# A change to a kernel

A Trainium2 kernel in raw Bass. Each change is traced through the code before it is run; then its result is given, and at the end why.

## The inputs

From the reference program:

~~~python
kernel_name = 'mk_prb_d1_jaxref_r4_c3cc49'
_drawn_inputs = setup_inputs
def setup_inputs(seed: int=0):
    np.random.seed(seed)
    _w = jnp.asarray
    def _L0_attn_setup():
        import jax, jax.numpy as jnp
        import numpy as np
        N_HEAD = 16
        N_EMBED = 512
        N_BLOCK = 512
        THETA = 10000.0
        def _rope_cos_sin(n_head, head_dim):
            freqs = THETA ** (-(jnp.arange(0, head_dim, 2, dtype=jnp.float32) / head_dim))
            t = jnp.arange(n_head, dtype=jnp.float32)
            ang = jnp.outer(t, freqs)
            return (jnp.cos(ang)[None, :, None, :], jnp.sin(ang)[None, :, None, :])
        def _apply_rope(x, cos, sin):
            B, H, T, hd = x.shape
            xp = x.reshape(B, H, T, hd // 2, 2)
            a, b = (xp[..., 0], xp[..., 1])
            out = jnp.stack([a * cos - b * sin, a * sin + b * cos], axis=-1)
            return out.reshape(B, H, T, hd)
        key = jax.random.key(seed)
        ks = jax.random.split(key, 5)
        E = N_EMBED
        x = jax.random.normal(ks[0], (2, 512, E), dtype=jnp.float32)
        s = 1.0 / np.sqrt(E)
        w_attn = jax.random.normal(ks[1], (E, 3 * E), dtype=jnp.float32) * s
        b_attn = jnp.zeros((3 * E,), dtype=jnp.float32)
        w_proj = jax.random.normal(ks[2], (E, E), dtype=jnp.float32) * s
        b_proj = jnp.zeros((E,), dtype=jnp.float32)
        return {'x': x, 'w_attn': w_attn, 'b_attn': b_attn, 'w_proj': w_proj, 'b_proj': b_proj}
    _L0_attn_in = _L0_attn_setup()
    def _L0_ffn_setup():
        import jax, jax.numpy as jnp
        import numpy as np
        TOP_K = 2
        key = jax.random.key(seed)
        k1, k2, k3, k4 = jax.random.split(key, 4)
        B, S, H, I, E = (2, 256, 512, 352, 8)
        hidden_states = jax.random.normal(k1, (B, S, H), dtype=jnp.float32)
        gate_w = jax.random.normal(k2, (E, H), dtype=jnp.float32) * (1.0 / np.sqrt(H))
        w1 = jax.random.normal(k3, (E, 2 * I, H), dtype=jnp.float32) * (1.0 / np.sqrt(H))
        w2 = jax.random.normal(k4, (E, H, I), dtype=jnp.float32) * (1.0 / np.sqrt(I))
        return {'hidden_states': hidden_states, 'gate_w': gate_w, 'w1': w1, 'w2': w2}
    _L0_ffn_in = _L0_ffn_setup()
    _d = {'L0_attn_x': _L0_attn_in['x'], 'L0_attn_w_attn': _L0_attn_in['w_attn'], 'L0_attn_b_attn': _L0_attn_in['b_attn'], 'L0_attn_w_proj': _L0_attn_in['w_proj'], 'L0_attn_b_proj': _L0_attn_in['b_proj'], 'L0_ffn_gate_w': _L0_ffn_in['gate_w'], 'L0_ffn_w1': _L0_ffn_in['w1'], 'L0_ffn_w2': _L0_ffn_in['w2']}
    _x0 = _d['L0_attn_x']
    _d['L0_attn_x'] = jax.random.normal(jax.random.fold_in(jax.random.key(seed), 1), (2, 1024, 512), dtype=_x0.dtype)
    del _x0
    return _d
def setup_inputs(seed=0):
    import zlib
    import numpy as np
    out = dict(_drawn_inputs(seed))
    spreads = {'L0_attn_b_attn': (0.0, 0.8), 'L0_attn_b_proj': (0.0, 0.1)}
    factors = {}
    for name, (base, spread) in spreads.items():
        noise = np.random.default_rng([zlib.crc32(name.encode()), seed]).standard_normal(out[name].shape)
        drawn = base * np.exp(spread * noise) if base else spread * noise
        out[name] = jnp.asarray(drawn.astype(out[name].dtype))
    for name, factor in factors.items():
        out[name] = (out[name] * factor).astype(out[name].dtype)
    return out
~~~

## The kernel

This version passes the check below. Parts that the changes do not touch are left out, as marked.

~~~python
import concourse.bass as bass
from concourse import mybir
from contextlib import ExitStack
F32 = mybir.dt.float32
F32R = mybir.dt.float32r
BF16 = mybir.dt.bfloat16
U32 = mybir.dt.uint32
I32 = mybir.dt.int32
ALU = mybir.AluOpType
ACT = mybir.ActivationFunctionType
AX = mybir.AxisListType
P = 128
B, S, D = 2, 1024, 512
T = B * S
H, HD = 16, 32
DK = D // P
CH = 512
NCH = T // CH
TPC = CH // P
NT = T // P
E, I, TOPK = 8, 352, 2
HG = P // HD
NG = H // HG
QK_TILES = 2 * NG
EPS = 1e-5
SCALE = float(D) ** -0.5
NEG = -3.0e38
# ... lines 28 to 32 left out
def as_f32(ap):
    return ap.bitcast(F32)
# ... lines 35 to 37 left out
    def sbuf(self, name, shape, dtype):
        return self.ctx.enter_context(self.nc.sbuf_tensor(name, shape, dtype))
    def psum(self, name, shape, dtype=F32):
        return self.ctx.enter_context(self.nc.psum_tensor(name, shape, dtype))
    def sem(self, name):
        return self.ctx.enter_context(self.nc.semaphore(name))
def project_qkv(nc, keep, scratch, x, w_attn, bias_qk, bias_qk_pair, bias_v, gate_t, rope_cos, rope_sin,
                rope_cos_col, rope_sin_col):
    ctx = ExitStack()
    with ctx:
# ... lines 48 to 53 left out
        turned = [keep["o_t"][:, i, :].rearrange("p (k n) -> p k n", n=D) for i in range(2)]
# ... lines 55 to 77 left out
        ident = m.sbuf("ident", [P, P], F32)
# ... lines 79 to 89 left out
        carrier = m.sbuf("carrier", [P, 1], F32)
# ... lines 91 to 94 left out
        RING = 6
# ... lines 96 to 139 left out
        def _(sp):
# ... lines 141 to 176 left out
        def _(pool):
# ... lines 178 to 188 left out
            for i, (lo, hi) in enumerate(parts[1:]):
                w = w_raw[:, :, lo:hi]
                pair = w.rearrange("p k (n two) -> p k n two", two=2)
# ... lines 192 to 210 left out
        def _(act):
# ... lines 212 to 223 left out
            for a in range(TPC // 2):
                nc.scalar.activation(xn[:, a, :], x_raw[:, a, 0:D], ACT.Identity, bias=shift[:, a:a + 1],
                                     scale=rstd[:, a:a + 1]).then_inc(xn_done, 1)
# ... lines 227 to 262 left out
        def _(dve):
# ... lines 264 to 268 left out
            def invert(lo, hi, number):
                r, v, t = rstd[:, lo:hi], mean_var[:, lo:hi, 1], newton[:, lo:hi]
                dve.wait_ge(root_done, number)
                link(nc.vector.reciprocal(r, root[:, lo:hi]))
                link(nc.vector.tensor_tensor(t, r, r, ALU.mult))
                link(nc.vector.scalar_tensor_tensor(t, v, EPS, t, ALU.add, ALU.mult))
                link(nc.vector.tensor_scalar(t, t, -0.5, 1.5, ALU.mult, ALU.add))
                nc.vector.tensor_tensor(r, r, t, ALU.mult).then_inc(rstd_done, 1)
                dve.wait_ge(rstd_done, number)
# ... lines 278 to 348 left out
            def chunk(c):
# ... lines 350 to 355 left out
                if first:
                    dve.wait_ge(whi_done, 2)
                    nc.vector.tensor_tensor(w_lo[:, :, 2 * D:3 * D], w_raw[:, :, 2 * D:3 * D], as_f32(w_hi[:, :, 2 * D:3 * D]),
                                            ALU.subtract).then_inc(wlo_done, 1)
                u = U_GATE
                dve.wait_ge(bank_full, c * USES + (u + 1))
                nc.vector.tensor_copy(logits_t[0:E, :], banks[u % RING][0:E, :]).then_inc(bank_free, 1)
                if first:
# ... lines 364 to 366 left out
                    nc.vector.tensor_tensor(bias_rot, bias_rot, bias_tmp, ALU.add).then_inc(bias_done, 1)
# ... lines 368 to 370 left out
                for a in range(TPC):
# ... lines 372 to 374 left out
                    nc.vector.tensor_tensor(st_v[:, a, :], banks[u % RING][:], bias_v_row[:], ALU.add).then_inc(v_ready, 1)
# ... lines 376 to 385 left out
                nc.vector.tensor_copy(logits[:], banks[u % RING][:].rearrange("p (a q) -> p a q", q=P)[:, :, 0:E]).then_inc(bank_free, 1)
                if first:
                    invert(TPC, NT, 2)
                for i in range(QK_TILES):
                    u = U_QK + i
                    dve.wait_ge(hi_done, c * HI + (DK + i + 1))
                    nc.vector.scalar_tensor_tensor(st_lo[:, i % STG, :], banks[u % RING][:], bias_rot[:, i:i + 1],
                                                   as_f32(st_hi[:, i % STG, :]), ALU.add, ALU.subtract).then_inc(st_ready, 1)
# ... lines 394 to 403 left out
        def _(pe):
# ... lines 405 to 407 left out
            def claim(c, u):
                if u >= RING:
                    sem, per, number = reads[u - RING]
                    pe.wait_ge(sem, c * per + (number + (QK_TILES if sem is st_ready else 0)))
                else:
                    pe.wait_ge(st_ready, c * QK_TILES + (QK_TILES - RING + u + 1))
# ... lines 414 to 422 left out
            with pe.Fori(0, NCH) as c:
# ... lines 424 to 447 left out
                for i in range(QK_TILES):
                    u = U_QK + i
                    if i % NG == 0:
                        pe.wait_ge(wqk_done, i // NG + 1)
# ... lines 452 to 455 left out
def route(nc, m, keep, count_banks):
# ... lines 457 to 459 left out
    before = m.sbuf("before", [P, P], BF16)
# ... lines 461 to 466 left out
    base = m.sbuf("base", [P, E], F32)
    place = m.sbuf("place", [P, NT, E], F32)
# ... lines 469 to 472 left out
    consts, pool_chain = m.sem("consts_r"), m.sem("pool_chain_r")
    chain, counted = m.sem("chain_r"), m.sem("counted")
    route_done = m.sem("route_done")
    def pool_part(pool):
        nc.gpsimd.iota(iota_rows[:], pattern=[[P, NT]], base=0, channel_multiplier=0,
                       allow_small_or_imprecise_dtypes=True).then_inc(consts, 1)
        nc.gpsimd.iota(iota_tile[:], pattern=[[1, SLOT_TILES]], base=0, channel_multiplier=0,
                       allow_small_or_imprecise_dtypes=True).then_inc(consts, 1)
        pool.wait_ge(consts, 2)
        nc.gpsimd.memset(ones[:], 1.0).then_inc(consts, 1)
        nc.gpsimd.memset(before[:], 0.0).then_inc(pool_chain, 1)
        pool.wait_ge(pool_chain, 1)
        nc.gpsimd.affine_select(out=before[:], in_=before[:], compare_op=ALU.is_ge, fill=1.0, base=0,
                                pattern=[[-1, P]], channel_multiplier=1).then_inc(consts, 1)
    def pe_part(pe):
        pe.wait_ge(consts, 4)
        rows = both[:].rearrange("p a e -> p (a e)")
        nc.tensor.matmul(rank_ps[:, 0:NT * E], before[:], rows, start=True, stop=True).then_inc(counted, 1)
        nc.tensor.matmul(total_ps[:, 0:NT * E], ones[:], rows, start=True, stop=True).then_inc(counted, 1)
    def dve_part(dve):
        n = [0]
        def link(ins):
            n[0] += 1
            ins.then_inc(chain, 1)
# ... lines 497 to 500 left out
        dve.wait_ge(consts, 4)
        dve.wait_ge(counted, 2)
        link(V.tensor_copy(prefix[0][:, NT // 2:, :], total_ps[:, 0:NT * E].rearrange("p (a e) -> p a e", e=E)))
        at, step = 0, 1
        while step < NT:
            now, then = prefix[1 - at], prefix[at]
            link(V.tensor_tensor(now[:, NT // 2:, :], then[:, NT // 2:, :], then[:, NT // 2 - step:NT // 2 - step + NT, :], ALU.add))
            at, step = 1 - at, 2 * step
# ... lines 509 to 524 left out
        V.tensor_copy(keep["slot"][:], slot_f[:])
# ... lines 526 to 529 left out
        V.tensor_copy(keep["tile_expert"][:], owner[:, 1, :]).then_inc(route_done, 1)
    return pool_part, pe_part, dve_part, route_done
def experts(nc, keep, scratch, x, b_proj, w1_t, w2_t, out):
    ctx = ExitStack()
    with ctx:
        m = Memory(nc, ctx)
        o_t, tile_expert = keep["o_t"], keep["tile_expert"]
# ... lines 537 to 540 left out
        ident = m.sbuf("ident3", [P, P], F32)
        RES = 4
        res = m.sbuf("res", [P, RES, D], F32)
        rows = m.sbuf("rows", [P, 2, D], F32)
# ... lines 545 to 550 left out
        carrier = m.sbuf("carrier_y", [P, 2], F32)
# ... lines 552 to 563 left out
        turned, turned_read = m.sem("rows_turned"), m.sem("rows_t_done")
# ... lines 565 to 571 left out
        def run_tiles(engine, tile, start=0):
# ... lines 573 to 583 left out
        def _(sp):
            def tile(i, r, half):
                if not early(i):
                    sp.wait_ge(turned, i - 1)
                sp.dma_start(rows[:, r:r + 1, :], in_rows[bass.ds(i, 1), :, 0:D].rearrange("a p d -> p a d")).then_inc(rows_in[r], 16)
            tile(0, 0, 0)
            tile(1, 1, 0)
            for a in range(NT + RES - 1):
                if a < NT:
                    sp.dma_start(res[:, a % RES, :], x_rows[a]).then_inc(res_in[a % RES], 16)
                if a >= RES - 1:
                    done = a - (RES - 1)
                    sp.wait_ge(res_done, done + 1)
                    sp.dma_start(acc_rows[done], o_t[:, :, done * P:(done + 1) * P]).then_inc(acc_started, 16)
            run_tiles(sp, tile, 2)
            sp.wait_ge(added, 16 * SLOT_TILES)
            for b in range(B):
                sp.dma_start(out[b], scratch["acc"][b * S:(b + 1) * S, :]).then_inc(stored, 16)
            sp.wait_ge(stored, 16 * B)
        @block.gpsimd
        def _(pool):
            nc.gpsimd.memset(ident[:], 0.0).then_inc(pool_chain, 1)
# ... lines 606 to 609 left out
            for a in range(NT):
                pool.wait_ge(res_in[a % RES], 16 * (a // RES + 1))
                nc.gpsimd.tensor_tensor(res[:, a % RES, :], res[:, a % RES, :], bp[:], ALU.add).then_inc(biased, 1)
            for e in range(E):
                pool.wait_ge(weights_in[e], 3 * 16)
                pool.sem_inc(expert_ready, 1)
            def load_tag(i, r):
                pool.dma_start(tag[:, r:r + 1, :], in_rows[bass.ds(i, 1), :, D:XW].rearrange("a p d -> p a d")).then_inc(tag_in[r], 16)
            def tile(i, r, half):
# ... lines 619 to 623 left out
                nc.gpsimd.tensor_tensor(carrier[:, r:r + 1], ident[:, 0:1], ident[:, 0:1], ALU.mult).then_inc(carried, 1)
                pool.indirect_dma_start(out=scratch["acc"], out_offset=bass.IndirectOffsetOnAxis(
                    ap=tag[:, r, 0:1].bitcast(U32), axis=0), in_=y[:, r, :], in_offset=None, compute_op=ALU.add).then_inc(added, 16)
# ... lines 627 to 633 left out
        def _(act):
            act.dma_start(bp[:], b_proj.partition_broadcast(P)).then_inc(bp_in, 16)
            def rows_to_sbuf(i, r):
                act.wait_ge(turned, i + 1)
                if not early(i):
                    act.wait_ge(gu_full, 2 * (i - 1))
                nc.scalar.copy(rows_t[r][:], turn_ps[:]).then_inc(turned_read, 1)
            def y_to_sbuf(i, r, half):
# ... lines 642 to 645 left out
                nc.scalar.activation(y[:, r, :], down[r][:], ACT.Copy, scale=tag[:, r, 1:2]).then_inc(y_read, 1)
# ... lines 647 to 667 left out
        def _(dve):
            for a in range(NT):
                dve.wait_ge(proj_full, a + 1)
                dve.wait_ge(biased, a + 1)
                nc.vector.tensor_tensor(o_t[:, :, a * P:(a + 1) * P], gu[a % 2][0][:].rearrange("p (g t) -> p g t", t=P),
                                        res[:, a % RES, :].rearrange("p (g t) -> p g t", t=P), ALU.add).then_inc(res_done, 1)
# ... lines 674 to 679 left out
            def tile(i, r, half):
# ... lines 681 to 686 left out
                nc.vector.tensor_tensor(hidden[r][:], gu[r][1][:, 0:I], gated[:], ALU.mult).then_inc(hidden_done, 1)
# ... lines 688 to 690 left out
        def _(pe):
            def turn_rows(i, r, half):
# ... lines 693 to 697 left out
                last.then_inc(turned, 1)
# ... lines 699 to 704 left out
            def turn_hidden(i, r):
# ... lines 706 to 708 left out
                for k, (at, n) in enumerate(I_TILES):
                    last = nc.tensor.transpose(hid_ps[0:n, k * P:(k + 1) * P], hidden[r][:, at:at + n], ident[:])
                last.then_inc(hid_turned, 1)
            def down_product(i, r, e):
# ... lines 713 to 715 left out
                for k, (at, n) in enumerate(I_TILES):
                    last = nc.tensor.matmul(down[r][:], hidden_t[r][0:n, k, :],
                                            w2[0:n, bass.ds(e, 1), k, :].rearrange("p o n -> p (o n)"),
                                            start=(k == 0), stop=(k == len(I_TILES) - 1))
                last.then_inc(y_full, 1)
            def expert_of(i):
                return pe.value_load(tile_expert[0:1, bass.ds(i, 1)], min_val=0, max_val=E - 1)
            def tile(i, r, half):
                if past(i, 2):
                    before = expert_of(i - 2)
                e = expert_of(i)
                if past(i, 2):
                    down_product(i - 2, r, before)
# ... lines 729 to 736 left out
                    turn_hidden(i - 1, 1 - r)
                if not (isinstance(i, int) and i == SLOT_TILES - 1):
                    turn_rows(i + 1, 1 - r, half if r == 0 else half + 1)
                up(i, r, e, 1)
            pe.wait_ge(ident_done, 1)
            for a in range(NT):
                if a >= 2:
                    pe.wait_ge(res_done, a - 1)
                if a == NT - 1:
                    turn_rows(0, 0, 0)
                for g in range(NG):
                    last = nc.tensor.matmul(gu[a % 2][0][:], o_t[:, g, a * P:(a + 1) * P], wp[:, g, :],
                                            start=(g == 0), stop=(g == NG - 1))
                last.then_inc(proj_full, 1)
            run_tiles(pe, tile)
            down_product(SLOT_TILES - 2, 1, expert_of(SLOT_TILES - 2))
            turn_hidden(SLOT_TILES - 1, 0)
            down_product(SLOT_TILES - 1, 0, expert_of(SLOT_TILES - 1))
def attend(nc, keep, scratch, w_proj):
    PAIR = 2
    PAIRS = HG // PAIR
    SETS = B * PAIRS
    ROUNDS = NG * SETS
# ... lines 760 to 807 stand in the diff
        mb = [m.psum(f"maxima{r}", [P, CH]) for r in range(RING)]
        scattered = m.sem("scattered")
        w_proj_in = m.sem("w_proj_in")
        numbered, weighted = m.sem("rows_numbered"), m.sem("rows_weighted")
        masked, v_ones = m.sem("probs_masked"), m.sem("v_ones")
# ... lines 813 to 896 stand in the diff
            nc.gpsimd.iota(keep["x_rows"][:, :, D].bitcast(U32), pattern=[[P, NT]], base=0, channel_multiplier=1).then_inc(numbered, 1)
            pool.wait_ge(numbered, 1)
            for t in (ident, ident16, mask_m, mask_t):
                nc.gpsimd.memset(t[:], 0.0).then_inc(blank, 1)
            pool.wait_ge(blank, 4)
# ... lines 902 to 908 stand in the diff
            pool.wait_ge(consts, 4)
            for i in range(SETS):
# ... lines 911 to 917 stand in the diff
                    pool.wait_ge(scattered, 16 * j * NT)
                nc.gpsimd.tensor_copy(keep["x_rows"][:, :, D + 1], keep["weight"][:, j, :]).then_inc(weighted, 1)
                pool.wait_ge(weighted, j + 1)
# ... lines 921 to 1120 stand in the diff
        "qk_hi": nc.dram_tensor("qk_hi", [2 * D, T], F32).ap(),
        "qk_lo": nc.dram_tensor("qk_lo", [2 * D, T], F32).ap(),
# ... lines 1123 to 1128 stand in the diff
        m = Memory(nc, ctx)
        keep = {
            "o_t": m.sbuf("o_t", [P, NG, T], F32),
            "w_proj": m.sbuf("w_proj", [P, NG, D], F32),
            "slot": m.sbuf("slot", [P, TOPK, NT], U32),
            "weight": m.sbuf("weight", [P, TOPK, NT], F32),
            "tile_expert": m.sbuf("tile_expert", [1, SLOT_TILES], I32),
        }
        with ExitStack() as until_attended:
            m = Memory(nc, until_attended)
            keep["x_rows"] = m.sbuf("x_rows", [P, NT, XW], F32)
            keep["mask"] = m.sbuf("mask", [P, TOPK, NT, E], F32)
            keep["both"] = m.sbuf("both", [P, NT, E], BF16)
            project_qkv(nc, keep, scratch, x, w_attn, bias_qk, bias_qk_pair, bias_v, gate_t, rope_cos, rope_sin,
                        rope_cos_col, rope_sin_col)
            attend(nc, keep, scratch, w_proj)
        experts(nc, keep, scratch, x, b_proj, w1_t, w2_t, out)
def kernel(L0_attn_x, L0_attn_w_attn, L0_attn_b_attn, L0_attn_w_proj, L0_attn_b_proj, L0_ffn_gate_w, L0_ffn_w1, L0_ffn_w2):
    import numpy as np
    import concourse.bacc as bacc
    from concourse.bass_utils import run_bass_kernel_spmd
    half = HD // 2
    freqs = np.float32(10000.0) ** (-(np.arange(0, HD, 2, dtype=np.float32) / np.float32(HD)))
# ... lines 1152 to 1158 left out
    pair = b_qk.reshape(-1, 2)[:, ::-1].reshape(-1)
    laid_out = {
        "x": L0_attn_x, "w_attn": L0_attn_w_attn, "bias_qk": columns(b_qk), "bias_qk_pair": columns(pair),
        "bias_v": b[2 * D:], "w_proj": L0_attn_w_proj, "b_proj": L0_attn_b_proj,
# ... lines 1163 to 1168 left out
    for name, value in laid_out.items():
        a = np.ascontiguousarray(value)
        arrays[f"in_{name}"] = a
        args.append(nc.dram_tensor(f"in_{name}", a.shape, mybir.dt.from_np(a.dtype), kind="ExternalInput").ap())
    args.append(nc.dram_tensor("out_0", (B, S, D), F32, kind="ExternalOutput").ap())
# ... lines 1174 to 1176 left out
~~~

## The check

Each version is built for the chip and then run in the instruction-level simulator with its race detector on. The run must end, and the outputs must be finite and agree with the reference within bounds. A version can fail by a data race, a semaphore race, a deadlock, NaN or inf, wrong values, a read of memory that it has not written, or a refusal by the build. The simulator fills memory that was never written with NaN and refuses most reads of bytes that still belong to an earlier tile.

## Change 1, to the kernel above

~~~diff
--- before.py
+++ after.py
@@ -760,48 +760,53 @@
     TQ = S // P
     NC = S // CH
     STACK = 3 * HD + 2
+    UNITS_AHEAD = 2
     steps = [(c, j) for c in range(NC) for j in range((c + 1) * TPC)]
     NS = len(steps)
-    units = [(h, i, c) for h in range(PAIR) for i in range(TQ) for c in range(i // TPC + 1)]
+    diagonals = [k for k, (c, j) in enumerate(steps) if j >= c * TPC]
+    units = [(h, t, c) for h in range(PAIR) for t in range(TQ) for c in range(t // TPC + 1)]
     NU = len(units)
-    PER = NU // NS
-    LEAD = 1
+    BATCH = 2
+    NB = NS // BATCH
+    PER = NU // NB
     RING = 3
-    TURN_STEP = 2
-    TURN_AT = TURN_STEP * PER
-    TURN_BANK = TURN_AT % RING
-    def place(u):
-        return u + (u >= TURN_AT)
-    def bank_at(at):
-        return 1 if at == NU else at % RING
-    def bank_before(at, turned):
-        back, bank = 0, bank_at(at)
-        while True:
-            at -= 1
-            if at < 0:
-                back, at = back + 1, NU
-            if bank_at(at) == bank and (turned or at != TURN_AT):
-                return back, at
+    PR = 2 * BATCH
+    TURN_BATCH = 1
+    STAGES = 4
+    SPANS = NG * B
+    PAGE = HG * S // P
+    places = [("unit", n, u) for n in range(UNITS_AHEAD - 1) for u in range(NU)]
+    for u in range(NU):
+        if u == NU // 2:
+            places.append(("turn", 0, 0))
+        places.append(("unit", UNITS_AHEAD - 1, u))
+    for n in range(ROUNDS):
+        for s in range(NB):
+            if s == TURN_BATCH and n + 1 < ROUNDS:
+                places.append(("turn", n + 1, 0))
+            if n + UNITS_AHEAD < ROUNDS:
+                places += [("unit", n + UNITS_AHEAD, u) for u in range(s * PER, (s + 1) * PER)]
+    place_of = {what: at for at, what in enumerate(places)}
     ctx = ExitStack()
     with ctx:
         m = Memory(nc, ctx)
         q_st = [m.sbuf(f"q_stack{i}", [P, PAIR, S], F32R) for i in range(SETS)]
         k_st = [m.sbuf(f"k_stack{i}", [P, PAIR, S], F32R) for i in range(SETS)]
         v_st = [m.sbuf(f"v_ones{i}", [P, TQ, PAIR, 2 * HD], F32) for i in range(SETS)]
-        PR = 4
         probs = m.sbuf("probs", [P, PR, PAIR, CH], F32)
-        o_raw = m.sbuf("o_raw", [P, NC, CH], F32)
-        sums = m.sbuf("sums", [P, NC, CH], F32)
-        inv = m.sbuf("inv", [P, NC, CH], F32)
+        stage = [m.sbuf(f"stage{i}", [P, CH], F32) for i in range(STAGES)]
+        totals = m.sbuf("totals", [P, PAGE], F32)
+        shares = m.sbuf("shares", [P, PAGE], F32)
+        share_rows = m.sbuf("share_rows", [P, S], F32)
         mx = [m.sbuf(f"mx{i}", [P, PAIR, TQ], F32) for i in range(2)]
         mx_far = m.sbuf("mx_far", [P, PAIR, TQ - TPC], F32)
+        masked_scores = [m.sbuf(f"masked_scores{r}", [P, CH], F32) for r in range(RING)]
         row_hi = m.sbuf("row_hi", [PAIR * TQ, P], F32R)
         row_lo = m.sbuf("row_lo", [PAIR * TQ, P], F32R)
         ident = m.sbuf("ident2", [P, P], F32)
         ident16 = m.sbuf("ident16", [P, P], BF16)
-        mask_m = m.sbuf("mask_m", [P, P], BF16)
+        mask_m = m.sbuf("mask_m", [P, CH], F32)
         mask_t = m.sbuf("mask_t", [P, P], BF16)
-        carrier = m.sbuf("carrier_p", [P, SETS * NS], F32)
         o_t = keep["o_t"]
         scores_t = [m.psum(f"scores_t{r}", [P, CH]) for r in range(RING)]
         o_acc = [m.psum(f"o_acc{c}", [P, CH]) for c in range(NC)]
@@ -813,84 +818,106 @@
         blank, consts, minus_ones = m.sem("blank"), m.sem("consts"), m.sem("minus_ones")
         loaded = [m.sem(f"stack_in{i}") for i in range(SETS)]
         row_in = m.sem("row_in")
-        m_full = m.sem("m_full")
-        m_free = m.sem("m_free")
-        mx_done, turned = m.sem("mx_done"), m.sem("mx_turned")
+        m_full, m_free = m.sem("m_full"), m.sem("m_free")
+        far_done, mx_done, turned = m.sem("mx_far_done"), m.sem("mx_done"), m.sem("mx_turned")
         row_hi_done, row_lo_done = m.sem("row_hi_done"), m.sem("row_lo_done")
         st_full = m.sem("st_full")
         exp_done = m.sem("exp_done")
         pv_done = m.sem("pv_done")
-        o_read = m.sem("o_read")
-        norm_done = m.sem("norm_done")
-        inv_done = m.sem("inv_done")
-        PIECES = 8
+        staged = m.sem("o_staged")
+        stage_out = [m.sem(f"stage_out{i}") for i in range(STAGES)]
+        totals_in, shares_done = m.sem("totals_in"), m.sem("shares_done")
+        shares_out, share_rows_in = m.sem("shares_out"), m.sem("share_rows_in")
+        scaled = m.sem("o_scaled")
         LOADS = 6 + PAIR
-        NORMS = NC * PIECES
+        OUTS = 2 * PAIR
         def stack_rows(name):
             return scratch[name].rearrange("(r h d) t -> r d h t", r=2, d=HD)
         v_rows = scratch["v"].rearrange("(a p) (h d) -> h p a d", p=P, d=HD)
+        totals_flat = scratch["totals"].rearrange("s h t -> s (h t)").rearrange("s (p k) -> s p k", p=P)
+        shares_flat = scratch["shares"].rearrange("s h t -> s (h t)").rearrange("s (p k) -> s p k", p=P)
         route_pool, route_pe, route_dve, route_done = route(nc, m, keep, scores_t[0:2])
         block = ctx.enter_context(nc.Block())
-        def run_rounds(engine, round_):
-            round_(0, 0, 0)
-            with engine.Fori(0, NG - 1) as g:
-                for s in range(1, SETS + 1):
-                    round_(g * SETS + s, s % SETS, g + s // SETS)
-            for s in range(1, SETS):
-                round_((NG - 1) * SETS + s, s, NG - 1)
-        def below(n, number):
-            return n < number if isinstance(n, int) else number > 1
-        PW = CH // PIECES
-        NORM_FROM = TPC + 3
-        LAG = 1
-        NORM_LATE = NS - NORM_FROM
-        def norm_number(n, c, q):
-            return (n - 1) * (NORMS // PAIRS) + (c * PIECES + q + 1)
-        def norm_at(n, i, g, k, norm):
-            if isinstance(n, int) and n == ROUNDS - 1:
-                for q in range(2 * (k - NORM_FROM), 2 * (k - NORM_FROM) + 2):
-                    if 0 <= q < PIECES:
-                        norm(n, i, g, 0, q)
-            elif i % PAIRS == PAIRS - 1:
-                if k >= NORM_FROM:
-                    norm(n, i, g, 0, k - NORM_FROM)
-            elif not (isinstance(n, int) and n == 0):
-                c, q = divmod(k + NORM_LATE, PIECES)
-                if c < NC:
-                    norm(n - 1, (i - 1) % SETS, g - (i == 0), c, q)
-        diagonals = [k for k, (c, j) in enumerate(steps) if j >= c * TPC]
-        def diagonal(k):
-            return k in diagonals
+        def set_of(n):
+            return n % SETS, n // SETS
+        def span_of(n):
+            i, g = set_of(n)
+            return g * B + i // PAIRS
+        def stage_of(n, c):
+            return (n * NC + c) % STAGES, (n * NC + c) // STAGES
+        def last_stage_uses(span):
+            last = PAIRS * (span + 1) * NC
+            return [(slot, (last - 1 - slot) // STAGES + 1) for slot in range(STAGES)]
         @block.sync
         def _(sp):
-            for s, n in ((exp_done, RING), (pv_done, PR), (o_read, NC), (norm_done, NORMS)):
-                sp.sem_inc(s, n)
-            def load(i, g):
+            def load(n):
+                i, g = set_of(n)
                 b, pair = i // PAIRS, i % PAIRS
                 toks = slice(b * S, (b + 1) * S)
+                heads = slice(g * HG + pair * PAIR, g * HG + pair * PAIR + PAIR)
+                if n >= SETS:
+                    sp.wait_ge(pv_done, (n - SETS + 1) * NS)
                 for part, r, (hi0, hi1, lo) in ((q_st[i], 0, (0, 2, 1)), (k_st[i], 1, (0, 1, 2))):
                     for at, name in ((hi0, "qk_hi"), (lo, "qk_lo"), (hi1, "qk_hi")):
                         sp.dma_start(as_f32(part[at * HD:(at + 1) * HD, :, :]),
-                                     stack_rows(name)[r, :, bass.ds(g * HG + pair * PAIR, PAIR), toks]).then_inc(loaded[i], 16)
+                                     stack_rows(name)[r, :, heads, toks]).then_inc(loaded[i], 16)
                 for h in range(PAIR):
-                    src = v_rows[bass.ds(g * HG + pair * PAIR + h, 1), :, b * TQ:(b + 1) * TQ, :]
-                    sp.dma_start(v_st[i][:, :, h, 0:HD], src.rearrange("o p a d -> (o p) a d")).then_inc(loaded[i], 16)
-            def rows(n, i):
+                    src = v_rows[heads.start + h, :, b * TQ:(b + 1) * TQ, :]
+                    sp.dma_start(v_st[i][:, :, h, 0:HD], src).then_inc(loaded[i], 16)
+            def rows(n):
+                i, _ = set_of(n)
                 sp.wait_ge(row_lo_done, n + 1)
                 for at, row in ((3 * HD, row_hi), (3 * HD + 1, row_lo)):
                     sp.dma_start(as_f32(q_st[i][at:at + 1, :, :].rearrange("o h (i t) -> o (h i) t", t=P)),
                                  as_f32(row[:])).then_inc(row_in, 16)
-            def round_(n, i, g):
-                if below(n, ROUNDS - 3):
-                    if not (isinstance(n, int) and n == 0):
-                        sp.wait_ge(pv_done, n * NS + PR)
-                    load((i + 3) % SETS, g + (i + 3) // SETS)
-                if below(n, ROUNDS - 1):
-                    rows(n + 1, (i + 1) % SETS)
-            for i in range(3):
-                load(i, 0)
-            rows(0, 0)
-            run_rounds(sp, round_)
+            def sort_out(n, c):
+                i, g = set_of(n)
+                b, pair = i // PAIRS, i % PAIRS
+                slot, _ = stage_of(n, c)
+                sp.wait_ge(staged, n * NC + c + 1)
+                for h in range(PAIR):
+                    head = pair * PAIR + h
+                    sp.dma_start(scratch["totals"][span_of(n), head:head + 1, c * CH:(c + 1) * CH],
+                                 stage[slot][(2 * h + 1) * HD:(2 * h + 1) * HD + 1, :]).then_inc(stage_out[slot], 16)
+                for h in range(PAIR):
+                    head = pair * PAIR + h
+                    sp.dma_start(o_t[head * HD:(head + 1) * HD, g, b * S + c * CH:b * S + (c + 1) * CH],
+                                 stage[slot][2 * h * HD:(2 * h + 1) * HD, :]).then_inc(stage_out[slot], 16)
+            def load_totals(span):
+                for slot, uses in last_stage_uses(span):
+                    sp.wait_ge(stage_out[slot], 16 * OUTS * uses)
+                sp.dma_start(totals[:], totals_flat[span]).then_inc(totals_in, 16)
+            def store_shares(span):
+                sp.wait_ge(shares_done, span + 1)
+                sp.dma_start(shares_flat[span], shares[:]).then_inc(shares_out, 16)
+            def spread_shares(span):
+                sp.wait_ge(shares_out, 16 * (span + 1))
+                if span:
+                    sp.wait_ge(scaled, span)
+                for h in range(HG):
+                    sp.dma_start(share_rows[h * HD:(h + 1) * HD, :],
+                                 scratch["shares"][span, h, :].partition_broadcast(HD)).then_inc(share_rows_in, 16)
+            for n in range(SETS - 1):
+                load(n)
+            rows(0)
+            for n in range(ROUNDS):
+                if n + SETS - 1 < ROUNDS:
+                    load(n + SETS - 1)
+                if n:
+                    sort_out(n - 1, NC - 1)
+                if n % PAIRS == 1 and n > PAIRS:
+                    spread_shares(n // PAIRS - 1)
+                if n + 1 < ROUNDS:
+                    rows(n + 1)
+                if n % PAIRS == 0 and n:
+                    load_totals(n // PAIRS - 1)
+                sort_out(n, 0)
+                if n % PAIRS == 0 and n:
+                    store_shares(n // PAIRS - 1)
+            sort_out(ROUNDS - 1, NC - 1)
+            load_totals(SPANS - 1)
+            store_shares(SPANS - 1)
+            spread_shares(SPANS - 1)
         @block.gpsimd
         def _(pool):
             route_pool(pool)
@@ -902,7 +929,8 @@
             for t in (ident, ident16):
                 nc.gpsimd.affine_select(out=t[:], in_=t[:], compare_op=ALU.not_equal, fill=1.0, base=0,
                                         pattern=[[-1, P]], channel_multiplier=1).then_inc(consts, 1)
-            nc.gpsimd.affine_select(out=mask_m[:], in_=mask_m[:], compare_op=ALU.is_ge, fill=NEG, base=0,
+            own = mask_m[:, CH - P:CH]
+            nc.gpsimd.affine_select(out=own, in_=own, compare_op=ALU.is_ge, fill=NEG, base=0,
                                     pattern=[[-1, P]], channel_multiplier=1).then_inc(consts, 1)
             nc.gpsimd.affine_select(out=mask_t[:], in_=mask_t[:], compare_op=ALU.is_ge, fill=NEG, base=0,
                                     pattern=[[1, P]], channel_multiplier=-1).then_inc(consts, 1)
@@ -911,7 +939,7 @@
                 nc.gpsimd.memset(as_f32(k_st[i][3 * HD:STACK, :, :]), -1.0).then_inc(minus_ones, 1)
             pool.wait_ge(minus_ones, SETS)
             for i in range(SETS):
-                nc.gpsimd.memset(v_st[i][:, :, :, HD:2 * HD], 1.0).then_inc(v_ones, 1)
+                nc.gpsimd.memset(v_st[i][:, :, :, HD:2 * HD], 1.0 / SCALE).then_inc(v_ones, 1)
             pool.wait_ge(route_done, 1)
             for j in range(TOPK):
                 if j:
@@ -921,200 +949,191 @@
                 for a in range(NT):
                     pool.indirect_dma_start(out=scratch["routed"], out_offset=bass.IndirectOffsetOnAxis(
                         ap=keep["slot"][:, j, a:a + 1], axis=0), in_=keep["x_rows"][:, a, :], in_offset=None).then_inc(scattered, 16)
-            def norm(n, i, g, c, q):
-                b, cols = i // PAIRS, slice(q * PW, (q + 1) * PW)
-                pool.wait_ge(inv_done, norm_number(n, c, q))
-                nc.gpsimd.tensor_tensor(o_t[:, bass.ds(g, 1), b * S + c * CH + q * PW:b * S + c * CH + (q + 1) * PW],
-                                        o_raw[:, c:c + 1, cols], inv[:, c:c + 1, cols], ALU.mult).then_inc(norm_done, 1)
-            def round_(n, i, g):
+            def scale_span(span):
+                g, b = span // B, span % B
+                part = o_t[:, g, b * S:(b + 1) * S]
+                pool.wait_ge(share_rows_in, 16 * HG * (span + 1))
+                for slot, uses in last_stage_uses(span):
+                    pool.wait_ge(stage_out[slot], 16 * OUTS * uses)
+                nc.gpsimd.tensor_tensor(part, part, share_rows[:], ALU.mult).then_inc(scaled, 1)
+            for n in range(ROUNDS):
                 for k in range(NS):
-                    if diagonal(k) and not (isinstance(n, int) and n == 0):
-                        pool.wait_ge(exp_done, n * (PAIR * NS) + (PAIR * (k + 1) + RING))
+                    if n and k in diagonals:
+                        pool.wait_ge(exp_done, (n * NS + k + 1) * PAIR)
                         p = probs[:, k % PR, :, 0:P]
-                        at = i * len(diagonals) + diagonals.index(k)
-                        nc.gpsimd.tensor_tensor(carrier[:, at:at + 1], ident[:, 0:1], ident[:, 0:1], ALU.mult)
                         nc.gpsimd.affine_select(out=p, in_=p, compare_op=ALU.is_ge, fill=0.0, base=0,
                                                 pattern=[[0, PAIR], [1, P]], channel_multiplier=-1).then_inc(masked, 1)
-                    if k >= LAG:
-                        norm_at(n, i, g, k - LAG, norm)
-                    elif not (isinstance(n, int) and n == 0):
-                        norm_at(n - 1, (i - 1) % SETS, g - (i == 0), k - LAG + NS, norm)
-            run_rounds(pool, round_)
-            for k in range(NS - LAG, NS):
-                norm_at(ROUNDS - 1, SETS - 1, NG - 1, k, norm)
-            for q in range(PIECES):
-                norm(ROUNDS - 1, SETS - 1, NG - 1, 1, q)
+                    if k == TPC - 1 and n % PAIRS == 1 and n > PAIRS:
+                        scale_span(n // PAIRS - 1)
+            scale_span(SPANS - 1)
             pool.wait_ge(scattered, 16 * TOPK * NT)
+            pool.wait_ge(scaled, SPANS)
         @block.scalar
         def _(act):
             def row_high(n):
                 act.wait_ge(turned, n + 1)
-                if not (isinstance(n, int) and n == 0):
+                if n:
                     act.wait_ge(row_in, n * 32)
-                nc.scalar.copy(row_hi[:], mb[TURN_BANK][0:PAIR * TQ, 0:P]).then_inc(row_hi_done, 1)
-            def o_out(n, i, c, h, row):
-                at = (i % PAIRS * PAIR + h) * HD
-                to = (o_raw, sums)[row][at:at + HD, c, :]
-                if h == 0 and row == 0:
-                    act.wait_ge(pv_done, n * NS + ((c + 1) * (c + 2) // 2 * TPC + PR))
-                    if i % PAIRS == 0:
-                        act.wait_ge(norm_done, n * (NORMS // PAIRS) + (c + 1) * PIECES)
-                ins = nc.scalar.activation(to, o_acc[c][(2 * h + row) * HD:(2 * h + row + 1) * HD, :], ACT.Copy,
-                                           scale=1.0 if row else SCALE)
-                if h == 1 and row == 1:
-                    ins.then_inc(o_read, 1)
-            def round_(n, i, g):
+                nc.scalar.copy(row_hi[:], mb[place_of["turn", n, 0] % RING][0:PAIR * TQ, 0:P]).then_inc(row_hi_done, 1)
+            def stage_bank(n, c):
+                slot, uses = stage_of(n, c)
+                act.wait_ge(pv_done, n * NS + (c + 1) * (c + 2) // 2 * TPC)
+                if uses:
+                    act.wait_ge(stage_out[slot], 16 * OUTS * uses)
+                nc.scalar.copy(stage[slot][:], o_acc[c][:]).then_inc(staged, 1)
+            row_high(0)
+            act.dma_start(keep["w_proj"][:], w_proj.rearrange("(g p) d -> p g d", p=P)).then_inc(w_proj_in, 16)
+            for n in range(ROUNDS):
                 for k, (c, j) in enumerate(steps):
                     w = min(CH, (c + 1) * CH - j * P)
+                    step = n * NS + k
                     for h in range(PAIR):
-                        e = PAIR * k + h
-                        act.wait_ge(st_full, n * (PAIR * NS) + (e + 1))
-                        if h == 0:
-                            act.wait_ge(pv_done, n * NS + (k + 1))
+                        e = PAIR * step + h
+                        act.wait_ge(st_full, e + 1)
+                        if h == 0 and step >= PR:
+                            act.wait_ge(pv_done, step - PR + 1)
                         nc.scalar.activation(probs[:, k % PR, h, 0:w], scores_t[e % RING][:, 0:w], ACT.Exp).then_inc(exp_done, 1)
-                        if k in (1, 2) and not (isinstance(n, int) and n == 0):
-                            o_out(n - 1, (i - 1) % SETS, 1, k - 1, h)
-                        if k in (TPC + 1, TPC + 2):
-                            o_out(n, i, 0, k - TPC - 1, h)
-                    if k == TURN_STEP and below(n, ROUNDS - 1):
+                    if k == BATCH * (TURN_BATCH + 1) - 1 and n + 1 < ROUNDS:
                         row_high(n + 1)
-            row_high(0)
-            act.dma_start(keep["w_proj"][:], w_proj.rearrange("(g p) d -> p g d", p=P)).then_inc(w_proj_in, 16)
-            run_rounds(act, round_)
-            for h in range(PAIR):
-                for row in range(2):
-                    o_out(ROUNDS - 1, SETS - 1, 1, h, row)
+                    if k == 2 * BATCH - 1 and n:
+                        stage_bank(n - 1, NC - 1)
+                    if k == TPC + 2 * BATCH - 1:
+                        stage_bank(n, 0)
+            stage_bank(ROUNDS - 1, NC - 1)
             act.wait_ge(w_proj_in, 16)
         @block.vector
         def _(dve):
-            def unit(n, i, u):
+            def unit(n, u):
                 h, t, c = units[u]
                 w = min(CH, (t + 1) * P - c * CH)
-                dve.wait_ge(m_full, n * NU + (u + 1))
-                to = mx[i % 2][:, h, t:t + 1] if c == 0 else mx_far[:, h, t - TPC:t - TPC + 1]
-                nc.vector.tensor_reduce(to, mb[bank_at(place(u))][:, 0:w], AX.X, ALU.max).then_inc(m_free, 1)
-            def join(n, i):
-                dve.wait_ge(m_free, n * NU + NU)
-                far = mx[i % 2][:, :, TPC:TQ]
+                bank = place_of["unit", n, u] % RING
+                scores = mb[bank][:, 0:w]
+                to = mx[n % 2][:, h, t:t + 1] if c == 0 else mx_far[:, h, t - TPC:t - TPC + 1]
+                dve.wait_ge(m_full, n * NU + u + 1)
+                if t // TPC == c:
+                    nc.vector.tensor_tensor_reduce(out=masked_scores[bank][:, 0:w], in0=scores, in1=mask_m[:, CH - w:CH],
+                                                   scale=1.0, scalar=NEG, op0=ALU.add, op1=ALU.max,
+                                                   accum_out=to).then_inc(m_free, 1)
+                else:
+                    nc.vector.tensor_reduce(to, scores, AX.X, ALU.max).then_inc(m_free, 1)
+            def join(n):
+                dve.wait_ge(m_free, (n + 1) * NU)
+                far = mx[n % 2][:, :, TPC:TQ]
                 nc.vector.tensor_tensor(far, far, mx_far[:], ALU.max).then_inc(mx_done, 1)
             def row_low(n):
                 dve.wait_ge(row_hi_done, n + 1)
-                nc.vector.tensor_tensor(row_lo[:], mb[TURN_BANK][0:PAIR * TQ, 0:P], as_f32(row_hi[:]), ALU.subtract).then_inc(row_lo_done, 1)
-            def invert(n, i, g, c, q):
-                cols = slice(q * PW, (q + 1) * PW)
-                dve.wait_ge(o_read, n * NC + (c + 1 + NC))
-                dve.wait_ge(norm_done, norm_number(n, c, q))
-                nc.vector.reciprocal(inv[:, c, cols], sums[:, c, cols]).then_inc(inv_done, 1)
-            def round_(n, i, g):
-                for k in range(NS):
-                    if k == TURN_STEP + 1 and below(n, ROUNDS - 1):
-                        row_low(n + 1)
-                    if below(n, ROUNDS - 2):
-                        for u in range(k * PER, (k + 1) * PER):
-                            unit(n + 2, (i + 2) % SETS, u)
-                    norm_at(n, i, g, k, invert)
-                if below(n, ROUNDS - 2):
-                    join(n + 2, (i + 2) % SETS)
+                nc.vector.tensor_tensor(row_lo[:], mb[place_of["turn", n, 0] % RING][0:PAIR * TQ, 0:P], as_f32(row_hi[:]),
+                                        ALU.subtract).then_inc(row_lo_done, 1)
+            def share(span):
+                dve.wait_ge(totals_in, 16 * (span + 1))
+                if span:
+                    dve.wait_ge(shares_out, 16 * span)
+                nc.vector.reciprocal(shares[:], totals[:]).then_inc(shares_done, 1)
             route_dve(dve)
-            for u in range(NU):
-                unit(0, 0, u)
-            join(0, 0)
-            for u in range(NU):
-                if u == TURN_AT + 2:
-                    row_low(0)
-                unit(1, 1, u)
-            join(1, 1)
-            run_rounds(dve, round_)
-            for q in range(PIECES):
-                invert(ROUNDS - 1, SETS - 1, NG - 1, 1, q)
+            dve.wait_ge(consts, 4)
+            for n in range(UNITS_AHEAD):
+                for u in range(NU):
+                    unit(n, u)
+                    if n == UNITS_AHEAD - 1 and u == NU // 2 + 1:
+                        row_low(0)
+                join(n)
+            for n in range(ROUNDS):
+                for s in range(NB):
+                    for u in range(s * PER, (s + 1) * PER):
+                        if n + UNITS_AHEAD < ROUNDS:
+                            unit(n + UNITS_AHEAD, u)
+                        if u == TURN_BATCH * PER + 1 and n + 1 < ROUNDS:
+                            row_low(n + 1)
+                    if s == NB - 2 and n % PAIRS == 0 and n:
+                        share(n // PAIRS - 1)
+                if n + UNITS_AHEAD < ROUNDS:
+                    join(n + UNITS_AHEAD)
+            share(SPANS - 1)
         @block.tensor
         def _(pe):
-            def claim(n, at):
-                back, before = bank_before(at, not (isinstance(n, int) and n == 0))
-                if isinstance(n, int) and n < back:
+            def claim(at):
+                if at < RING:
                     return
-                if before == TURN_AT:
-                    pe.wait_ge(row_lo_done, n - back)
+                what, n, u = places[at - RING]
+                if what == "turn":
+                    pe.wait_ge(row_lo_done, n + 1)
                 else:
-                    number = before - (before > TURN_AT) + 1
-                    pe.wait_ge(m_free, min(n * NU - back * NU + number, ROUNDS * NU) if isinstance(n, int) else n * NU + (number - back * NU))
-            def unit(n, i, u):
+                    pe.wait_ge(m_free, n * NU + u + 1)
+            def unit(n, u):
                 h, t, c = units[u]
+                i, _ = set_of(n)
                 w = min(CH, (t + 1) * P - c * CH)
-                diag = t // TPC == c
-                claim(n, place(u))
-                out = mb[bank_at(place(u))]
-                last = nc.tensor.matmul(out[:, 0:w], q_st[i][0:3 * HD, h, t * P:(t + 1) * P],
-                                        k_st[i][0:3 * HD, h, c * CH:c * CH + w], start=True, stop=not diag)
-                if diag:
-                    last = nc.tensor.matmul(out[:, w - P:w], ident16[:], mask_m[:], start=False, stop=True)
-                last.then_inc(m_full, 1)
-            def turn(n, i, frame):
+                at = place_of["unit", n, u]
+                claim(at)
+                nc.tensor.matmul(mb[at % RING][:, 0:w], q_st[i][0:3 * HD, h, t * P:(t + 1) * P],
+                                 k_st[i][0:3 * HD, h, c * CH:c * CH + w], start=True, stop=True).then_inc(m_full, 1)
+            def turn(n):
+                at = place_of["turn", n, 0]
                 pe.wait_ge(mx_done, n + 1)
-                claim(frame, TURN_AT)
-                nc.tensor.transpose(mb[TURN_BANK][0:PAIR * TQ, 0:P], mx[i % 2][:].rearrange("p h i -> p (h i)"), ident[:]).then_inc(turned, 1)
-            def scores(n, i, k, h):
+                claim(at)
+                nc.tensor.transpose(mb[at % RING][0:PAIR * TQ, 0:P], mx[n % 2][:].rearrange("p h i -> p (h i)"), ident[:]).then_inc(turned, 1)
+            def scores(n, k, h):
                 c, j = steps[k]
+                i, _ = set_of(n)
                 t0 = max(c * CH, j * P)
                 w = (c + 1) * CH - t0
-                diag = diagonal(k) and isinstance(n, int) and n == 0
-                e = PAIR * k + h
-                pe.wait_ge(exp_done, n * (PAIR * NS) + (e + 1))
+                diag = n == 0 and k in diagonals
+                e = PAIR * (n * NS + k) + h
+                if k == 0 and h == 0:
+                    pe.wait_ge(row_in, (n + 1) * 32)
+                if e >= RING:
+                    pe.wait_ge(exp_done, e - RING + 1)
                 out = scores_t[e % RING]
                 last = nc.tensor.matmul(out[:, 0:w], k_st[i][0:STACK, h, j * P:(j + 1) * P],
                                         q_st[i][0:STACK, h, t0:t0 + w], start=True, stop=not diag)
                 if diag:
                     last = nc.tensor.matmul(out[:, 0:P], ident16[:], mask_t[:], start=False, stop=True)
                 last.then_inc(st_full, 1)
-            def values(n, i, k):
+            def values(n, k):
                 c, j = steps[k]
+                i, _ = set_of(n)
                 w = min(CH, (c + 1) * CH - j * P)
-                if j == 0:
-                    pe.wait_ge(o_read, n * NC + (c + 1))
-                if diagonal(k) and not (isinstance(n, int) and n == 0):
-                    pe.wait_ge(masked, n * len(diagonals) + (diagonals.index(k) + 1 - len(diagonals)))
+                if j == 0 and n:
+                    pe.wait_ge(staged, (n - 1) * NC + c + 1)
+                if n and k in diagonals:
+                    pe.wait_ge(masked, (n - 1) * len(diagonals) + diagonals.index(k) + 1)
                 else:
-                    pe.wait_ge(exp_done, n * (PAIR * NS) + (PAIR * (k + 1) + RING))
+                    pe.wait_ge(exp_done, (n * NS + k + 1) * PAIR)
                 for h in range(PAIR):
                     last = nc.tensor.matmul(o_acc[c][2 * HD * h:2 * HD * (h + 1), CH - w:CH], v_st[i][:, j, h, :],
                                             probs[:, k % PR, h, 0:w], start=(j == 0), stop=(j == (c + 1) * TPC - 1))
                 last.then_inc(pv_done, 1)
-            def round_(n, i, g):
-                if below(n, ROUNDS - 2):
-                    pe.wait_ge(loaded[(i + 2) % SETS], (g + ((i + 2) // SETS + 1)) * 16 * LOADS)
-                for k in range(NS):
-                    if k == TURN_STEP and below(n, ROUNDS - 1):
-                        turn(n + 1, (i + 1) % SETS, n + 2)
-                    for h in range(PAIR):
-                        if k + LEAD < NS:
-                            scores(n, i, k + LEAD, h)
-                        elif below(n, ROUNDS - 1):
-                            if h == 0 and k + LEAD == NS:
-                                pe.wait_ge(row_in, n * 32 + 64)
-                            scores(n + 1, (i + 1) % SETS, k + LEAD - NS, h)
-                        if below(n, ROUNDS - 2):
-                            unit(n + 2, (i + 2) % SETS, k * PER + h)
-                    values(n, i, k)
             route_pe(pe)
             pe.wait_ge(consts, 4)
-            pe.wait_ge(loaded[0], 16 * LOADS)
-            for u in range(NU):
-                unit(0, 0, u)
-            pe.wait_ge(loaded[1], 16 * LOADS)
-            for u in range(NU):
-                if u == TURN_AT:
-                    turn(0, 0, 1)
-                unit(1, 1, u)
-            pe.wait_ge(row_in, 32)
+            for n in range(UNITS_AHEAD):
+                pe.wait_ge(loaded[n], 16 * LOADS)
+                for u in range(NU):
+                    if n == UNITS_AHEAD - 1 and u == NU // 2:
+                        turn(0)
+                    unit(n, u)
             pe.wait_ge(minus_ones, SETS)
             pe.wait_ge(v_ones, SETS)
             pe.wait_ge(route_done, 1)
-            for k in range(LEAD):
+            for k in range(BATCH):
                 for h in range(PAIR):
-                    scores(0, 0, k, h)
-            nc.disable_value_cache = True
-            run_rounds(pe, round_)
-            nc.disable_value_cache = False
+                    scores(0, k, h)
+            for n in range(ROUNDS):
+                ahead = n + UNITS_AHEAD
+                if ahead < ROUNDS:
+                    pe.wait_ge(loaded[ahead % SETS], (ahead // SETS + 1) * 16 * LOADS)
+                for s in range(NB):
+                    if s == TURN_BATCH and n + 1 < ROUNDS:
+                        turn(n + 1)
+                    for x in range(BATCH * PAIR):
+                        k, h = (s + 1) * BATCH + x // PAIR, x % PAIR
+                        if k < NS:
+                            scores(n, k, h)
+                        elif n + 1 < ROUNDS:
+                            scores(n + 1, k - NS, h)
+                        if ahead < ROUNDS:
+                            unit(ahead, s * PER + x)
+                    for k in range(s * BATCH, (s + 1) * BATCH):
+                        values(n, k)
 def attention_and_experts(nc, x, w_attn, bias_qk, bias_qk_pair, bias_v, w_proj, b_proj, gate_t, w1_t, w2_t,
                           rope_cos, rope_sin, rope_cos_col, rope_sin_col, out):
     scratch = {
@@ -1123,6 +1142,8 @@
         "v": nc.dram_tensor("v_all", [T, D], F32).ap(),
         "routed": nc.dram_tensor("routed", [CLEAR_TILES * P, XW], F32).ap(),
         "acc": nc.dram_tensor("acc", [T + P, D], F32).ap(),
+        "totals": nc.dram_tensor("totals_all", [NG * B, HG, S], F32).ap(),
+        "shares": nc.dram_tensor("shares_all", [NG * B, HG, S], F32).ap(),
     }
     ctx = ExitStack()
     with ctx:
~~~

### Trace

1. The diff, hunk by hunk.
- Constants: BATCH=2, NB=6, PER=4, PR=4, STAGES=4, SPANS=8, PAGE=32; a `places` list numbers the uses of the `mb` banks.
- SBUF: `o_raw`, `sums`, `inv`, `carrier` go; `stage` x4, `totals`, `shares`, `share_rows`, `masked_scores` x3 come; `mask_m` becomes F32 [P, CH].
- Semaphores: `o_read`, `norm_done`, `inv_done` and the initial `sem_inc`s go; `staged`, `stage_out`, `totals_in`, `shares_done`, `shares_out`, `share_rows_in`, `scaled` come.
- SP: static loads, output sorting, totals and shares through DRAM.
- Pool: mask on a slice, ones become 1/SCALE, `scale_span`.
- ACT: `stage_bank`. DVE: `tensor_tensor_reduce` masks, `share`. PE: batched schedule without the mask matmul.
- DRAM: `totals_all`, `shares_all` [8, 4, 1024].

2. Space. Added per partition: 8192 + 128 + 128 + 4096 + 6144 + 2048 = 20736 bytes. Removed: 12288 + 192 + 256 = 12736. Growth is 8000. Attend: 65536 (q, k) + 16384 (v) + 16384 (probs) + 2208 small + 20736 = 121248. Kept: 32768 + 8192 + about 32900 (`x_rows`, if XW is 514) + 1280 + under 1 KiB, about 75600. Sum about 196900, against about 212,800 usable. Route's buffers are partly left out; the printed ones are 512 bytes or so each, and 16 KB remains. PSUM: 3 `mb` + 3 `scores_t` + 2 `o_acc` = 8 banks, as before.

3. Bank ring `mb`. Places 0..23 are units of round 0; 24..35 are unit(1,0..11); 36 is turn 0 (bank 0); 37, 38 are unit(1,12), unit(1,13). Place 39 claims place 36: `pe.wait_ge(row_lo_done, n + 1)` = 1. DVE runs `row_low(0)` after unit(1,13), so no cycle. In the rounds the turn sits before unit 4 of batch 1 in both the list and the PE loop; `row_low(n+1)` follows unit 5, and unit 6 is the first to claim the turn's bank. At n=14 the turn has no units; it claims the place of unit(15,21), `m_free` >= 382. Counts match.

4. Does PE's claim in batch 1 deadlock with ACT? Unit 6 needs row_high(n+1), at ACT k=3. ACT k=3 needs scores k=3, issued in batch 0, and `pv_done` >= 12n. Turn(n+1) precedes those claims, and join(n+1) was issued at the end of DVE's round n-1. It closes.

5. Scores and probs. In batch s the last score needs exp e = 4s+4, step 2s+2; ACT there needs `pv_done, step - PR + 1` = 2s-1 of this round, and batch s-1 has issued values to 2s-1. In batch 5 the score of (n+1, k=1, h=1) needs exp of step 12n+12, so `pv_done` >= 12n+9; batch 4 gives values 8 and 9. The removed initial increments were folded out: `exp_done, e - RING + 1` and `(n * NS + k + 1) * PAIR` have no offset.

6. Diagonals are k = 0..3 and 8..11. Pool masks for n>=1 and PE waits `(n - 1) * len(diagonals) + index + 1`: n=1, k=0 gives 1; n=15, k=11 gives 120 = 15*8. The removed Pool carrier op wrote a scratch column only; its wait stands in front of `affine_select`.

7. The new DVE reduction. `in0` is PSUM, `in1` SBUF F32: one PSUM tensor, legal by the Trainium skill's PSUM page. For t=5, c=1, w=256, `mask_m[:, 256:512]` has its triangle in the last 128 columns, which are keys of tile 5. The fill holds where p - col < 0. -3e38 plus a score stays finite, and adding 0 is exact. The `scalar=NEG` start of the maximum is below every diagonal score. Who writes the mask? Pool's memset behind `blank` 4, then `own`, then `consts`; DVE has the new `dve.wait_ge(consts, 4)`.

8. Is `masked_scores[bank]` overwritten unordered? The next use is three or six places later; its `m_full` follows PE's wait on `m_free` of the earlier unit, through `row_lo_done` where a turn intervenes. Ordered. `accum_out` of `mx` columns: for t>=4, c=0 goes to `mx` without mask, c=1 to `mx_far` with it. `join` waits `(n + 1) * NU`. `mx[n % 2]` is rewritten in round n; row_low(n) in round n-1 had waited behind the transpose. The rewrite of `mx_far` after join(n) comes at unit 5 of the next round, behind a PE wait on `m_free` of a unit that DVE runs after join(n).

9. Row buffers. row_high(n) waits `row_in, n * 32`; rows(n+1) starts only after row_lo_done n+2, which follows ACT's wait for (n+1)*32. So no wait on `row_in` can be filled by a later pair.

10. Loads. load(n+3) in round n waits `pv_done` 12n and replaces set (n-1)%4, whose last reader is values(n-1, 11). PE waits `loaded` 128 times the use number; for ahead=15 that is 512. Good.

11. Staging. Bank index 2n+c gives the slot. (2,0): slot 0, uses 1, ACT waits 64, which is four DMAs of 16. stage_bank(n,0) at k=7 waits `pv_done` 12n+4, stage_bank(n-1,1) at k=3 of round n waits 12n. Values(n,4) waits `staged` 2n, values(n,0) waits 2n-1; ACT's order of stagings matches the numbering. All 128 partitions and 512 columns of `o_acc` are written at j=0, so the full copy reads nothing stale.

12. Content of rows: head h gives v at 64h..64h+31 and sum/SCALE at 64h+32..63. `stage[slot][(2 * h + 1) * HD ...]` takes the sum, `2 * h * HD` the values. Dividing by sum/SCALE gives SCALE times acc/sum, the former product.

13. Shares. Span 0 covers rounds 0 and 1; `last_stage_uses(0)` is 1 for each slot, span 1 gives 2, span 7 gives 8. At n=2 SP loads totals after `stage_out` 64 each, DVE shares at batch 4, SP stores after `shares_done` 1; at n=3 it waits `shares_out` 16 and spreads. 4096 values as [128, 32] flatten identically on both DRAM tensors. `shares` is rewritten after `shares_out, 16 * span`; `totals` is reloaded after SP saw `shares_done`; `share_rows` after `scaled, span`. DMA ordering rests on completion semaphores, as the Trainium skill's DMA page asks.

14. Could Pool at n=3, k=3 hang on `share_rows_in` 64? SP needs `staged` 6, from ACT at round 3, k=3, whose inputs need masks up to k=0 or so, already issued by Pool. It closes. SP's store_shares at even n stands after rows(n+1), and DVE batch 4 does not need later SP work. No cycle.

15. Could a wait on `stage_out` be met by a later use? ACT refills a slot only after the full count, so later increments exist only above it. Pool's late wait is monotone and safe. It also covers all eight head-chunk writes into `o_t` before the in-place multiply.

16. Tail: sort_out(15,1), totals 7, share(7), spread(7), scale_span(7), `scaled` 8. `w_proj`, scatters and share rows are all waited before the block ends. PE's scores wait for `route_done`, so route's use of `scores_t[0:2]` is over.

17. Forecast: no fault found. The riskiest new access is the masked reduction into `masked_scores` and `mx`, closed by the claim on `m_free` and by `dve.wait_ge(consts, 4)`. The remaining doubt is how the builder takes `tensor_tensor_reduce` with a maximum, on which the Trainium skill does not say anything. The version should pass.

Verdict before the run: it passes the check (chance of passing: 85 in 100).

### Result

The version passed the check. It also gave the right result on a Trainium2 chip.

## Why change 1 passed

A near version failed with a data race:

~~~text
RaceCondition: Single-core race (core 0)
WRITE(masked_scores) without proper synchronization with prior op WRITE(masked_scores) which is DVE instruction #258, but this WRITE is only synchronized with DVE instructions through #256.
[cut]
~~~

From that version to this one:

~~~diff
--- before.py
+++ after.py
@@ -801,5 +801,5 @@
         mx = [m.sbuf(f"mx{i}", [P, PAIR, TQ], F32) for i in range(2)]
         mx_far = m.sbuf("mx_far", [P, PAIR, TQ - TPC], F32)
-        masked_scores = m.sbuf("masked_scores", [P, CH], F32)
+        masked_scores = [m.sbuf(f"masked_scores{r}", [P, CH], F32) for r in range(RING)]
         row_hi = m.sbuf("row_hi", [PAIR * TQ, P], F32R)
         row_lo = m.sbuf("row_lo", [PAIR * TQ, P], F32R)
@@ -1007,9 +1007,10 @@
                 h, t, c = units[u]
                 w = min(CH, (t + 1) * P - c * CH)
-                scores = mb[place_of["unit", n, u] % RING][:, 0:w]
+                bank = place_of["unit", n, u] % RING
+                scores = mb[bank][:, 0:w]
                 to = mx[n % 2][:, h, t:t + 1] if c == 0 else mx_far[:, h, t - TPC:t - TPC + 1]
                 dve.wait_ge(m_full, n * NU + u + 1)
                 if t // TPC == c:
-                    nc.vector.tensor_tensor_reduce(out=masked_scores[:, 0:w], in0=scores, in1=mask_m[:, CH - w:CH],
+                    nc.vector.tensor_tensor_reduce(out=masked_scores[bank][:, 0:w], in0=scores, in1=mask_m[:, CH - w:CH],
                                                    scale=1.0, scalar=NEG, op0=ALU.add, op1=ALU.max,
                                                    accum_out=to).then_inc(m_free, 1)
@@ -1039,9 +1040,9 @@
             for n in range(ROUNDS):
                 for s in range(NB):
-                    if s == TURN_BATCH + 1 and n + 1 < ROUNDS:
-                        row_low(n + 1)
-                    if n + UNITS_AHEAD < ROUNDS:
-                        for u in range(s * PER, (s + 1) * PER):
+                    for u in range(s * PER, (s + 1) * PER):
+                        if n + UNITS_AHEAD < ROUNDS:
                             unit(n + UNITS_AHEAD, u)
+                        if u == TURN_BATCH * PER + 1 and n + 1 < ROUNDS:
+                            row_low(n + 1)
                     if s == NB - 2 and n % PAIRS == 0 and n:
                         share(n // PAIRS - 1)
~~~

The easiest place to break is the full-size output of `tensor_tensor_reduce`, which nothing reads but every diagonal unit writes. The near version sent all of these to one `masked_scores`. Consecutive diagonal units on Vector have no wait on each other: `dve.wait_ge(m_full, n * NU + u + 1)` reaches back only through PE's `claim`, which waits on `m_free` for the place `at - RING`, three earlier. At the first three places `claim` returns without any wait. The message shows such a gap: the prior write is #258, while the new one "is only synchronized with DVE instructions through #256". It does not show whether #256 was reached through `claim` or through an earlier wait. It does not name the units; likely they are neighbours in `units`.

The passing version writes `masked_scores[bank]`, with `bank = place_of["unit", n, u] % RING`. Two writes to one buffer are then at least three places apart. PE's claim of that bank waited for the earlier unit's `m_free`, or for `row_lo_done` where a turn lay between, the turn itself having claimed the bank first. The new unit's `m_full` wait inherits that order.

The diff also moves `row_low(n + 1)` from after unit 7 to after unit 5. That is a separate repair, which the race message does not report: by the printed code, unit 6's `claim` waits on `row_lo_done` for the turn's bank, so with the old placement PE and Vector would have waited for each other.

The rule comes from the message: with no drain between them, the checker wants a semaphore path even between two writes of Vector to the same buffer. The Trainium skill calls Vector's queue strict FIFO and measures only a stale read after a write, so it does not show that the near version's overwrite, of data nobody reads, does harm on a chip; that was not run.

The trace in hindsight. Step 8 decided it: it named the overwrite of `masked_scores[bank]` and closed it by the claim on `m_free`. Three details are false. Step 2, "512 bytes or so each": of route's printed buffers `place` takes 512 bytes per partition, but `before` takes 256 and `base` 32. Step 8, "three or six places later": in the rounds, with unit 3 at place p, unit 1 is at p-2, the turn at p+1, the unmasked unit 6 at p+4 and unit 9 at p+7, so nine also occurs; order still holds. Step 14, "masks up to k=0 or so": ACT reaches `row_high(4)` before `stage_bank(2, 1)`, and `turn(4)` follows values k=0 and k=1, so masks up to k=1 are needed; Pool has issued k=0 to 3. Step 2 guessed XW and lacked part of route's buffers. The pass settles that space fits and that the builder takes `tensor_tensor_reduce` with a maximum.

To carry over. When a fused reduction gains a full-size output that nobody reads, check that each rewrite of that scratch has a semaphore path from the previous write. Give it as many buffers as the reach of the existing bank claim, indexed by the same bank.
